# A change to a kernel

A Trainium2 kernel in Tile. Each change is traced through the code before it is run; then its result is given, and at the end why.

## The inputs

From the reference program:

~~~python
kernel_name = 'mk_sandwich_d2_jaxref_r8_be8f3e'
~~~

The reference program's inputs, by name, type and shape:

~~~text
L0_attn_x: float32 [4, 1024, 128]
L0_attn_Wqkv: float32 [384, 128]
L0_attn_Wout: float32 [128, 128]
L0_ffn_w_ln1: float32 [128]
L0_ffn_Wq: float32 [128, 1024]
L0_ffn_Wkva: float32 [128, 48]
L0_ffn_Wkvb: float32 [16, 512]
L0_ffn_Wo: float32 [1024, 128]
L0_ffn_w_ln2: float32 [128]
L0_ffn_Wgate: float32 [128, 8]
L0_ffn_expert_bias: float32 [8]
L0_ffn_Wg: float32 [8, 128, 64]
L0_ffn_Wu: float32 [8, 128, 64]
L0_ffn_Wd: float32 [8, 64, 128]
L0_ffn_sWg: float32 [1, 128, 64]
L0_ffn_sWu: float32 [1, 128, 64]
L0_ffn_sWd: float32 [1, 64, 128]
L1_attn_w_qkv: float32 [128, 384]
L1_ffn_U1: float32 [128, 32]
L1_ffn_V1: float32 [32, 512]
L1_ffn_b1: float32 [512]
L1_ffn_U2: float32 [512, 32]
L1_ffn_V2: float32 [32, 128]
L1_ffn_b2: float32 [128]
~~~

## The kernel

This version passes the check below. Parts that the changes do not touch are left out, as marked.

~~~python
import math
from collections import deque
from contextlib import ExitStack
import concourse.bass as bass
import concourse.tile as tile
from concourse import mybir
from concourse._compat import with_exitstack
from concourse.masks import make_identity
F32 = mybir.dt.float32
AF = mybir.ActivationFunctionType
ALU = mybir.AluOpType
AX = mybir.AxisListType
PSUM = bass.MemoryType.PSUM
P = 128
B, T, D = 4, 1024, 128
NT = T // P
H = 16
NG = 4
DK = 8
EPS = 1e-5
E, I = 8, 64
R = 16
NEG = -1e30
LEAST = -3e38
LIGHT = False
class Task:
    def __init__(self, gen, pieces=0):
        self.gen = gen
        self.left = pieces
        self.done = False
        self.ready = 0
    def piece(self, step=0):
        said = next(self.gen, self.gen)
        self.left = max(0, self.left - 1)
        if said is self.gen:
            self.done = True
            return True
        self.ready = step + (1 + said if said else 0 if said is LIGHT else 1)
        return said is LIGHT
    def finish(self):
        while not self.done:
            self.piece()
@with_exitstack
def sandwich(ctx: ExitStack, tc: tile.TileContext, a: dict, out: bass.AP):
    nc = tc.nc
    ET = mybir.EngineType
    ctx.enter_context(tc.manual_schedule(engines={ET.PE, ET.Activation, ET.DVE, ET.Pool, ET.SP}))
    const = ctx.enter_context(tc.tile_pool(name="const", bufs=1))
    pool1 = ctx.enter_context(tc.tile_pool(name="pool1", bufs=1))
# ... lines 50 to 55 stand in the diff
    def ctile(shape, name):
        return const.tile(shape, F32, tag=name, name=name)
    def load(shape, src, name):
        t = ctile(shape, name)
        nc.sync.dma_start(out=t, in_=src)
        return t
    def mtile(name):
        return ps_m.tile([P, 512], F32, tag="m", name=name)
    xs = []
    for b in range(B):
        xb = ctile([P, NT, D], f"x{b}")
        xs.append(xb)
        if b == 0:
            nc.sync.dma_start(out=xb, in_=a["L0_attn_x"][b].rearrange("(n p) d -> p n d", p=P))
    wqkv_n = pool2.tile([P, 4, D], F32, tag="ta", name="wqkv_n")
    nc.scalar.dma_start(out=wqkv_n[:, 0:3], in_=a["L0_attn_Wqkv"].rearrange("(s p) d -> p s d", p=P))
    nc.scalar.dma_start(out=wqkv_n[:, 3], in_=a["L0_attn_Wout"])
    for b in range(1, B):
        nc.sync.dma_start(out=xs[b], in_=a["L0_attn_x"][b].rearrange("(n p) d -> p n d", p=P))
    col = lambda v: v.rearrange("(p o) -> p o", o=1)
    stage = pool1.tile([P, 5 * 512], F32, tag="h", name="stage")
    wq = stage[:, 0 : H * 64]
    wkvb = stage[0:R, 1024 : 1024 + H * 32]
    wo_n = stage[:, 1536:2048].rearrange("p (g e) -> p g e", g=NG)
    w3_n = stage[:, 2048 : 2048 + 3 * D]
    nc.sync.dma_start(out=wq, in_=a["L0_ffn_Wq"])
    nc.sync.dma_start(out=wkvb, in_=a["L0_ffn_Wkvb"])
    wo_v = a["L0_ffn_Wo"].rearrange("(g j r) e -> j r g e", g=NG, j=4)
    for j in range(4):
        nc.sync.dma_start(out=wo_n[32 * j : 32 * j + 32], in_=wo_v[j, 0:32])
    nc.sync.dma_start(out=w3_n, in_=a["L1_attn_w_qkv"])
# ... lines 87 to 94 stand in the diff
    wu = load([P, E, I], a["L0_ffn_Wu"].rearrange("e c i -> c e i"), "wu")
    wd = load([P, E // 2, D], a["L0_ffn_Wd"].rearrange("(q w) i c -> (w i) q c", w=2), "wd")
    swg = load([P, I], a["L0_ffn_sWg"][0], "swg")
    swu = load([P, I], a["L0_ffn_sWu"][0], "swu")
    swd = load([I, D], a["L0_ffn_sWd"][0], "swd")
    u1 = load([P, 32], a["L1_ffn_U1"], "u1")
    v1 = load([32, 512], a["L1_ffn_V1"], "v1")
    b1 = load([P, 4], a["L1_ffn_b1"].rearrange("(f p) -> p f", p=P), "b1")
    u2 = load([P, 4, 32], a["L1_ffn_U2"].rearrange("(f p) r -> p f r", p=P), "u2")
    v2 = ctile([33, D], "v2")
    nc.sync.dma_start(out=v2[0:32], in_=a["L1_ffn_V2"])
    nc.sync.dma_start(out=v2[32:33], in_=a["L1_ffn_b2"].rearrange("(o c) -> o c", o=1))
    ident = ctile([P, P], "ident")
    make_identity(nc, ident)
    one_rows = ctile([P, 4], "one_rows")
    nc.gpsimd.memset(one_rows, 0.0)
    nc.gpsimd.affine_select(
        out=one_rows, in_=one_rows, compare_op=ALU.not_equal, fill=1.0, base=-DK, pattern=[[-32, 4]],
        channel_multiplier=1,
    )
    one_row = ctile([P, 1], "one_row")
    nc.vector.tensor_reduce(one_row, one_rows, AX.X, ALU.add)
    minus_half = ctile([P, NT], "minus_half")
    nc.gpsimd.memset(minus_half, -0.5)
    no_max = ctile([4, P], "no_max")
    nc.gpsimd.memset(no_max, 0.0)
    w1 = ctile([P, 4, D], "w1")
    psw = mtile("psw")
    for s in range(4):
        nc.tensor.transpose(psw[:, s * P : (s + 1) * P], wqkv_n[:, s, :], ident)
    nc.scalar.copy(w1.rearrange("p s e -> p (s e)"), psw)
# ... lines 126 to 135 stand in the diff
    def clear(t):
# ... lines 137 to 142 stand in the diff
            out=cmask, in_=cmask, compare_op=ALU.is_ge, fill=NEG, base=0, pattern=[[-1, P]], channel_multiplier=1
        )
        nc.gpsimd.memset(one_row2, 0.0)
        for j in range(2):
            nc.gpsimd.affine_select(
# ... lines 148 to 163 stand in the diff
        blocks = pool1.tile([P, NG, 4, R], F32, tag="attT", name="blocks")
        nc.gpsimd.memset(blocks, 0.0)
        psw = mtile("psw")
        for g in range(NG):
            nc.tensor.transpose(psw[:, R * g : R * g + R], wkvb[:, P * g : P * g + P], ident[0:R, 0:R])
        for j in range(4):
# ... lines 170 to 176 stand in the diff
        psw = mtile("psw")
        for g in range(NG):
# ... lines 179 to 193 stand in the diff
            nc.tensor.matmul(
                psw[64 * (g % 2) : 64 * (g % 2) + 64, (g // 2) * P : (g // 2 + 1) * P],
                lhsT=blocks[:, g].rearrange("p j c -> p (j c)"), rhs=wo_n[:, g, :], start=True, stop=True,
# ... lines 197 to 206 stand in the diff
        nc.vector.tensor_scalar(u2, u2, 0.5, None, ALU.mult)
        yield
    def stats(src, mv):
        for i in range(NT):
            st = pool3.tile([P, 6], F32, tag="st", name="st")
            nc.vector.bn_stats(st, src[:, i, :])
            nc.vector.bn_aggr(mv[:, i, :], st)
            if i % 2:
                yield LIGHT
    def new_stats():
        return pool4.tile([P, NT, 2], F32, tag="mv", name="mv")
    def inv_root(v, tag="rs"):
        rs = pool4.tile([P, NT], F32, tag=tag, name="rs")
# ... lines 220 to 241 stand in the diff
            yield LIGHT
    def transposed(dst, src, c, weight=None, at=None):
        ps = mtile("ps_t")
        for i in range(4):
            nc.tensor.transpose(ps[:, i * P : (i + 1) * P], src[:, 4 * c + i, :], ident)
        at = 512 * c if at is None else at
        cols = slice(at, at + 512)
        if weight is None:
            nc.scalar.copy(dst[:, cols], ps)
        else:
# ... lines 252 to 260 stand in the diff
            yield
    def project(packed, w, xT, copy):
        t = pool2.tile([P, T], F32, tag=f"packed{len(packed)}", name="packed")
        packed.append(t)
        for c in range(2):
            cols = slice(512 * c, 512 * c + 512)
            ps = mtile("ps_p")
            nc.tensor.matmul(ps, lhsT=w, rhs=xT[:, cols], start=True, stop=True)
            copy(t[:, cols], ps)
            yield
    def spread8(n, packed, g):
        t = strips[n % 3]
        for half, src in enumerate(packed):
            for j in range(4):
                nc.sync.dma_start(
# ... lines 276 to 293 stand in the diff
        yield 1
        ps = mtile("ps_n")
        nc.tensor.transpose(ps[0:16, 0:P], neg.rearrange("p q j -> p (q j)"), ident)
        nT = pool2.tile([16, P], F32, tag="nT", name="nT")
        nc.scalar.copy(nT, ps[0:16, 0:P])
        for q in range(4):
            at, j = slice((4 * h + q) * P, (4 * h + q + 1) * P), 4 * q
            for rows in places:
                n = rows.shape[0]
                nc.sync.dma_start(out=rows[:, at], in_=nT[j : j + n, :])
                j += n
        yield
    def out_projection(attT, w, c, evacuate):
        ps = mtile("ps_o")
        n = w.shape[1]
        for i in range(4):
            tok = slice(i * P, (i + 1) * P)
            for g in range(n):
                nc.tensor.matmul(
                    ps[:, i * P : (i + 1) * P], lhsT=attT[:, g, tok], rhs=w[:, g, :], start=g == 0, stop=g == n - 1
                )
        evacuate(c, ps.rearrange("p (i e) -> p i e", i=4))
    def to_tokens(num, dst, width):
        ps = mtile("ps_a")
        for i in range(4):
            nc.tensor.transpose(ps[:, i * P : (i + 1) * P], num[:, i * P : (i + 1) * P], ident)
        ps4 = ps.rearrange("p (i j r) -> p i j r", i=4, j=4)
        rec = pool2.tile([P, 4, 4], F32, tag="rec3", name="rec3")
        nc.vector.reciprocal(rec, ps4[:, :, :, width])
        nc.vector.tensor_tensor(
            dst.rearrange("p i (j d) -> p i j d", j=4), ps4[:, :, :, 0:width],
            rec.unsqueeze(3).to_broadcast([P, 4, 4, width]), ALU.mult,
        )
    class First:
# ... lines 328 to 353 stand in the diff
            if g == 0 and h == 0:
                self.att = pool2.tile([P, NT, D], F32, tag="y", name="att1")
            return self.att[:, 4 * h : 4 * h + 4, 32 * g : 32 * g + 32]
        def tail(self):
            b = self.b
            y = pool1.tile([P, NT, D], F32, tag="y1", name="y1")
# ... lines 360 to 391 stand in the diff
        def __init__(self, b):
            self.b = b
        def take_in(self):
            b = self.b
            self.att_free = False
            self.unit = {}
            mv = self.mv = pool3.tile([P, NT, 2], F32, tag="mv2", name="mv2")
            yield from stats(xs[b], mv)
            rs = self.rs = inv_root(mv[:, :, 1], "rs2")
            ms = pool2.tile([P, NT], F32, tag="ms", name="ms")
            nc.vector.tensor_tensor(ms, rs, rs, ALU.mult)
            nc.vector.tensor_tensor(ms, ms, mv[:, :, 1], ALU.mult)
# ... lines 404 to 411 stand in the diff
                transposed(self.xT, xr, c, wln1)
                yield
            self.v = pool2.tile([P, NT, 32], F32, tag="v2", name="v2l")
            nc.gpsimd.memset(self.v[:, :, R : R + 1], 1.0)
            nc.gpsimd.memset(self.v[:, :, R + 1 : 32], 0.0)
            ps = mtile("ps_v2")
            for kt in range(NT):
                nc.tensor.matmul(
                    ps[:, kt * R : (kt + 1) * R], lhsT=self.xT[:, kt * P : (kt + 1) * P], rhs=wkva[:, 0:R],
                    start=True, stop=True,
                )
            nc.scalar.copy(self.v[:, :, 0:R], ps[:, 0 : NT * R].rearrange("p (t c) -> p t c", t=NT))
            yield
# ... lines 425 to 437 stand in the diff
        def values(self, g, kt, j):
            return self.v[:, kt, :]
        def clip(self, o):
            pass
        def negate(self, g, h, mx):
# ... lines 443 to 464 stand in the diff
            yield from stats(x2, mv)
            ms = pool2.tile([P, NT], F32, tag="ms", name="ms")
            nc.vector.tensor_tensor(ms, mv[:, :, 0], mv[:, :, 0], ALU.mult)
# ... lines 468 to 474 stand in the diff
                transposed(xT, xr, c, wln2)
# ... lines 476 to 487 stand in the diff
                    )
                    th = pool2.tile([P, 512], F32, tag="ta", name="th")
                    nc.scalar.activation(th[0:n], pg[0:n], AF.Tanh, scale=0.5)
                    sg = pool2.tile([P, 512], F32, tag="tb", name="sg")
                    nc.vector.scalar_tensor_tensor(sg[0:n], th[0:n], 1.0, pg[0:n], ALU.add, ALU.mult)
                    yield
                    pu = mtile("pu")
                    nc.tensor.matmul(
                        pu[0:n], lhsT=both(wu) if pr < 4 else swu, rhs=xT[:, cols], start=True, stop=True
                    )
                    if pr == 4:
                        nc.vector.tensor_tensor(h[0:n, pr, :], sg[0:n], pu[0:n], ALU.mult)
# ... lines 500 to 510 stand in the diff
                    for pr in range(4):
                        nc.tensor.matmul(py[:, tok], lhsT=h[:, pr, tok], rhs=wd[:, pr, :], start=pr == 0, stop=False)
                    nc.tensor.matmul(py[:, tok], lhsT=h[0:I, 4, tok], rhs=swd, start=False, stop=True)
                t = slice(4 * c, 4 * c + 4)
                nc.vector.tensor_tensor(
                    x2[:, t, :], py.rearrange("p (i e) -> p i e", i=4), x2[:, t, :], ALU.add
                )
                yield
            yield from add_normed(b, x2)
    def gates(xT, combT):
        ps = mtile("ps_g")
        for i in range(NT):
            nc.tensor.matmul(
                ps[:, i * E : (i + 1) * E], lhsT=xT[:, i * P : (i + 1) * P], rhs=wgate, start=True, stop=True
            )
        g8 = lambda name: pool1.tile([P, NT, E], F32, tag=name, name=name)
        g1 = lambda name: pool1.tile([P, NT], F32, tag=name, name=name)
# ... lines 528 to 544 left out
        pr = g8("pr")
# ... lines 546 to 559 left out
        nc.vector.tensor_scalar(kept, rank, 1.5, 0.5, ALU.is_lt, ALU.mult)
        nc.vector.tensor_tensor(kept, kept, pr, ALU.mult)
        two = g1("two")
        nc.vector.tensor_reduce(two, kept, AX.X, ALU.add)
        nc.vector.tensor_scalar(two, two, 2.0, None, ALU.mult)
        rtwo = g1("rtwo")
        nc.vector.reciprocal(rtwo, two)
        comb = g8("comb")
        nc.vector.tensor_tensor(comb, kept, over(rtwo), ALU.mult)
        yield
        for c in range(2):
            ps = mtile("ps_ct")
            for i in range(4):
                nc.tensor.transpose(ps[0:E, i * P : (i + 1) * P], comb[:, 4 * c + i, :], ident)
            combT.append(pool2.tile([33, 512], F32, tag="pT", name="combT"))
# ... lines 575 to 583 stand in the diff
            yield from normed_transposed(self.b, self.xT, "xn")
# ... lines 585 to 590 stand in the diff
            t = spread8(n, self.packed, g)
            for j in range(4):
                nc.sync.dma_start(
# ... lines 594 to 612 stand in the diff
            return self.y[:, 4 * h : 4 * h + 4, 32 * g : 32 * g + 32]
# ... lines 614 to 619 stand in the diff
            y = pool1.tile([P, NT, D], F32, tag="y1", name="y4")
            for c in range(2):
                cols = slice(512 * c, 512 * c + 512)
                ps = mtile("ps_r")
                nc.tensor.matmul(ps[0:32, :], lhsT=u1, rhs=xT[:, cols], start=True, stop=True)
                pT = pool2.tile([33, 512], F32, tag="pT", name="pT")
                nc.scalar.copy(pT[0:32], ps[0:32, :])
                yield
                h = pool1.tile([P, 5, 512], F32, tag="h", name="h4")
                for f in range(4):
                    ph = mtile("ph")
                    nc.tensor.matmul(ph, lhsT=v1[:, f * P : (f + 1) * P], rhs=pT[0:32], start=True, stop=True)
                    xb = pool2.tile([P, 512], F32, tag="ta", name="xb")
                    nc.scalar.activation(xb, ph, AF.Identity, bias=b1[:, f : f + 1])
                    sq = pool2.tile([P, 512], F32, tag="tb", name="sq")
                    nc.scalar.activation(sq, ph, AF.Square, bias=b1[:, f : f + 1])
                    nc.gpsimd.tensor_scalar(sq, sq, 0.044715, 1.0, ALU.mult, ALU.add)
# ... lines 637 to 639 left out
                    nc.vector.scalar_tensor_tensor(h[:, f, :], sq, 1.0, xb, ALU.add, ALU.mult)
                    yield
                pq = mtile("pq")
                for f in range(4):
                    nc.tensor.matmul(pq[0:32, :], lhsT=u2[:, f, :], rhs=h[:, f, :], start=f == 0, stop=f == 3)
                qT = pool2.tile([33, 512], F32, tag="pT", name="qT4")
                nc.gpsimd.memset(qT[32:33, :], 1.0)
                nc.scalar.copy(qT[0:32, :], pq[0:32, :])
                yield
                po = mtile("po")
                for i in range(4):
                    tok = slice(i * P, (i + 1) * P)
                    nc.tensor.matmul(po[:, tok], lhsT=qT[:, tok], rhs=v2, start=True, stop=True)
                nc.scalar.copy(y[:, 4 * c : 4 * c + 4, :], po.rearrange("p (i e) -> p i e", i=4))
                yield
            yield from add_normed(b, y)
# ... lines 656 to 667 stand in the diff
    negated = {}
# ... lines 669 to 674 stand in the diff
                need_input(i // NG)
                prep[i].finish()
    def need_input(k):
        for i in range(k + 1):
            if not inputs[i].done:
                if i >= B:
                    need_tail(i - B)
                inputs[i].finish()
    def max_tiles(n):
        mx = {}
        for h in range(2):
            for qt in range(4 * h, 4 * h + 4):
                for c in range(h + 1):
                    for pp in (1, 0):
                        yield n, h, qt, c, pp, mx
    def max_step(n, h, qt, c, pp, mx):
        u, g = units[n]
        need_prep(n)
        if h not in mx:
            mx[h] = pool2.tile([P, 4, 2, 2, h + 1], F32, tag=f"mx{h}", name="mx")
        w = min(512, (qt + 1) * P - 512 * c)
        ps = ps_s.tile([P, 2, 512], F32, tag="s", name="ps_q")
# ... lines 697 to 709 left out
    def products(n, h, kt, state, pts, q0):
        u, g = units[n]
        last = 4 * h + 3
        if kt == 0:
            state["acc"] = ps_av.tile([P, 512], F32, tag="av", name="av")
        acc = state["acc"]
        for j in range(4):
            nc.tensor.matmul(
                acc[32 * j : 32 * j + 32, q0:512], lhsT=u.values(g, kt, j), rhs=pts[j // 2][:, j % 2, q0:512],
                start=kt == 0, stop=kt == last, tile_position=(0, 32 * j),
            )
        if kt == last:
            num = pool2.tile([P, 512], F32, tag="num", name="num")
            nc.scalar.copy(num, acc)
            def back():
                yield 1
# ... lines 726 to 737 stand in the diff
                tails[k] = Task(u.tail(), u.pieces[1])
                behind.append((24 * NG * (k + 2) - 6, tails[k]))
    def scores(n, h, kt, pps):
        u, g = units[n]
        q0 = max(0, kt * P - 512 * h)
        tiles = [ps_s.tile([P, 2, 512], F32, tag="s", name="ps_k") for pp in pps]
        for pp, ps in zip(pps, tiles):
            for jj in range(2):
                q, k = u.rows(g, pp, jj)
                nc.tensor.matmul(
                    ps[:, jj, q0:512], lhsT=k[:, kt * P : (kt + 1) * P], rhs=q[:, 512 * h + q0 : 512 * h + 512],
                    start=True, stop=True,
                )
# ... lines 751 to 757 stand in the diff
            nc.gpsimd.affine_select(
                out=pt[:, :, q0 : q0 + P], in_=pt[:, :, q0 : q0 + P], compare_op=ALU.is_ge, fill=0.0, base=0,
                pattern=[[0, 2], [1, P]], channel_multiplier=-1,
            )
        return pt
    def pick(at):
        while urgent and urgent[0].done:
            urgent.popleft()
        for t in urgent:
            if not t.done and t.ready <= at:
                return t, -1
# ... lines 769 to 775 stand in the diff
        while behind and behind[0][1].done:
            behind.popleft()
        if behind:
            found.append(behind[0])
        found = [(due - at - 1.4 * t.left, n, t) for n, (due, t) in enumerate(found) if t.ready <= at]
        if not found:
            return None, 0
        slack, n, t = min(found)
        return t, slack
    def other_work(at):
        light = 0
        while light < 2:
            t, slack = pick(at)
            if t is None:
                return
            if not t.piece(at):
                return
            light += 1
    maxima = deque(
# ... lines 795 to 802 stand in the diff
        need_prep(n)
        for h in range(2):
            if u.has_max and not negated[n, h].done:
                negated[n, h].finish()
            state = {}
            for kt in range(4 * h + 4):
                if not u.has_max:
# ... lines 810 to 816 stand in the diff
                            max_step(*maxima.popleft()[1])
                else:
                    pts = []
                    for pp in range(2):
                        (ps,), q0 = scores(n, h, kt, (pp,))
                        pts.append(weigh(n, h, kt, ps, q0))
                        if u.width == R:
# ... lines 824 to 831 stand in the diff
                waiting.append((n, h, kt, state, pts, q0))
    while waiting:
        products(*waiting.popleft())
    for t in urgent:
        t.finish()
    for due, t in behind:
        t.finish()
_INS = [
# ... lines 840 to 844 left out
def _rope_tables(np):
    freqs = np.float32(1.0) / np.float32(100000.0) ** (np.arange(0, 32, 2, dtype=np.float32) / np.float32(32))
    ang = np.outer(freqs, np.arange(T, dtype=np.float32)).astype(np.float32)
    cos, sin = np.ones((2, 64, T), np.float32), np.zeros((2, 64, T), np.float32)
# ... lines 849 to 870 left out
~~~

## The check

Each version is built for the chip and then run in the instruction-level simulator with its race detector on. The run must end, and the outputs must be finite and agree with the reference within bounds. A version can fail by a data race, a semaphore race, a deadlock, NaN or inf, wrong values, a read of memory that it has not written, or a refusal by the build. The simulator fills memory that was never written with NaN and refuses most reads of bytes that still belong to an earlier tile. Tile gives a tile its slot at its first write; tiles of one tag take their slots in the order in which the code first writes them, while other ready work may be reordered; a deadlock over slots is found when the kernel is built.

## Change 1, to the kernel above

~~~diff
--- before.py
+++ after.py
@@ -50,6 +50,7 @@
     pool2 = ctx.enter_context(tc.tile_pool(name="pool2", bufs=2))
     pool3 = ctx.enter_context(tc.tile_pool(name="pool3", bufs=3))
     pool4 = ctx.enter_context(tc.tile_pool(name="pool4", bufs=4))
+    pool6 = ctx.enter_context(tc.tile_pool(name="pool6", bufs=6))
     ps_s = ctx.enter_context(tc.tile_pool(name="ps_s", bufs=3, space=PSUM))
     ps_av = ctx.enter_context(tc.tile_pool(name="ps_av", bufs=1, space=PSUM))
     ps_m = ctx.enter_context(tc.tile_pool(name="ps_m", bufs=1, space=PSUM))
@@ -87,8 +88,10 @@
     wkva = load([P, 48], a["L0_ffn_Wkva"], "wkva")
     wln1 = load([P, 1], col(a["L0_ffn_w_ln1"]), "wln1")
     wln2 = load([P, 1], col(a["L0_ffn_w_ln2"]), "wln2")
-    cos = load([P, T], a["rope_cos"], "cos")
-    sin = load([P, T], a["rope_sin"], "sin")
+    cos, sin = ctile([P, T], "cos"), ctile([P, T], "sin")
+    for j in range(4):
+        nc.sync.dma_start(out=cos[32 * j : 32 * j + 32], in_=a["rope_cos"][32:64])
+        nc.sync.dma_start(out=sin[32 * j : 32 * j + 32], in_=a["rope_sin"][32:64])
     wgate = load([P, E], a["L0_ffn_Wgate"], "wgate")
     ebias = load([P, E], a["L0_ffn_expert_bias"].partition_broadcast(P), "ebias")
     wg = load([P, E, I], a["L0_ffn_Wg"].rearrange("e c i -> c e i"), "wg")
@@ -126,10 +129,11 @@
     cmask = ctile([P, P], "cmask")
     one_row2 = ctile([P, 1], "one_row2")
     tri = ctile([P, E, E], "tri")
-    e_sel = ctile([E, E, I], "e_sel")
-    w2q = ctile([P, H, 64], "w2q")
+    w2l = ctile([P, H, R], "w2l")
+    w2r = ctile([P, H, 32], "w2r")
     w2o = ctile([P, 2, D], "w2o")
-    wkr = ctile([P, 2, 64], "wkr")
+    wkl = ctile([P, 2, 64], "wkl")
+    wkr = ctile([P, 2, 32], "wkr")
     w3 = ctile([P, 3, D], "w3")
     swapped = [ctile([P, 512], f"swapped{i}") for i in range(2)]
     strips = [ctile([P, 2, T], f"strips{i}") for i in range(3)]
@@ -137,6 +141,13 @@
         nc.gpsimd.memset(t, 0.0)
         nc.gpsimd.tensor_tensor(t[:, 1], t[:, 1], one_row.to_broadcast([P, T]), ALU.add)
     clear(strips[0])
+    vs = [ctile([P, NT, H * (DK + 1) + 32 - DK - 1], f"vals{i}") for i in range(2)]
+    def by_head(v, t):
+        return v[:, t, 0 : H * (DK + 1)].rearrange("p t (h d) -> p t h d", h=H)
+    def ones_behind(v):
+        nc.gpsimd.memset(v, 0.0)
+        for t in range(2):
+            nc.gpsimd.memset(by_head(v, slice(4 * t, 4 * t + 4))[:, :, :, DK : DK + 1], 1.0)
     def prepare_weights():
         nc.gpsimd.memset(cmask, 0.0)
         nc.gpsimd.affine_select(
@@ -148,16 +159,9 @@
                 out=one_row2, in_=one_row2, compare_op=ALU.not_equal, fill=1.0, base=-64 * j - R, pattern=[[0, 1]],
                 channel_multiplier=1,
             )
-        for t in swapped:
-            nc.gpsimd.memset(t, 0.0)
         nc.gpsimd.memset(tri, 1.0)
         nc.gpsimd.affine_select(
             out=tri, in_=tri, compare_op=ALU.is_gt, fill=0.0, base=0, pattern=[[1, E], [-1, E]], channel_multiplier=0
-        )
-        nc.gpsimd.memset(e_sel, 0.0)
-        nc.gpsimd.affine_select(
-            out=e_sel, in_=e_sel, compare_op=ALU.not_equal, fill=1.0, base=0, pattern=[[-1, E], [0, I]],
-            channel_multiplier=1,
         )
         yield
         wq_h = wq.rearrange("p (h r) -> p h r", h=H)
@@ -170,7 +174,7 @@
             rows = slice(32 * j, 32 * j + 32)
             nc.vector.tensor_copy(blocks[rows, :, j, :], psw[rows, 0 : NG * R].rearrange("p (g c) -> p g c", g=NG))
         yield
-        wqn_T = pool1.tile([P, NG, P], F32, tag="att", name="wqn_T")
+        wqn_T = pool1.tile([P, NG, P], F32, tag="y1", name="wqn_T")
         wqn = pool2.tile([P, NG, P], F32, tag="ta", name="wqn")
         for g in range(NG):
             nc.gpsimd.tensor_copy(wqn[:, g].rearrange("p (j r) -> p j r", j=4), wq_h[:, 4 * g : 4 * g + 4, 0:32])
@@ -179,15 +183,14 @@
             nc.tensor.transpose(psw[:, g * P : (g + 1) * P], wqn[:, g], ident)
         nc.vector.tensor_copy(wqn_T.rearrange("p g x -> p (g x)"), psw)
         yield
-        nc.gpsimd.memset(w2q, 0.0)
-        nc.gpsimd.tensor_copy(w2q[:, :, 32:64], wq_h[:, :, 32:64])
+        nc.gpsimd.tensor_copy(w2r, wq_h[:, :, 32:64])
         psw = mtile("psw")
         for g in range(NG):
             nc.tensor.matmul(
                 psw[:, 64 * g : 64 * g + 64], lhsT=wqn_T[:, g, :], rhs=blocks[:, g].rearrange("p j c -> p (j c)"),
                 start=True, stop=True,
             )
-        nc.vector.tensor_copy(w2q[:, :, 0:R], psw[:, 0 : H * R].rearrange("p (h c) -> p h c", h=H))
+        nc.vector.tensor_copy(w2l.rearrange("p h c -> p (h c)"), psw[:, 0 : H * R])
         yield
         psw = mtile("psw")
         for g in range(NG):
@@ -197,10 +200,10 @@
             )
         nc.vector.tensor_copy(w2o.rearrange("p s e -> p (s e)"), psw[:, 0 : 2 * D])
         yield
-        nc.gpsimd.memset(wkr, 0.0)
+        nc.gpsimd.memset(wkl, 0.0)
         for j in range(2):
-            nc.gpsimd.tensor_copy(wkr[:, j, 0:R], wkva[:, 0:R])
-            nc.gpsimd.tensor_copy(wkr[:, j, 32:64], wkva[:, 16:48])
+            nc.gpsimd.tensor_copy(wkl[:, j, 0:R], wkva[:, 0:R])
+            nc.gpsimd.tensor_copy(wkr[:, j], wkva[:, 16:48])
         yield
         nc.gpsimd.tensor_copy(w3.rearrange("p s e -> p (s e)"), w3_n)
         nc.vector.tensor_scalar(swd, swd, 0.5, None, ALU.mult)
@@ -220,22 +223,30 @@
         nc.vector.tensor_scalar(rs, v, EPS, None, ALU.add)
         nc.gpsimd.tensor_tensor(rs, rs, minus_half, ALU.pow)
         return rs
-    def by_token(dst, src, t, op):
-        for c in range(2):
-            half = slice(4 * c, 4 * c + 4)
-            nc.gpsimd.tensor_tensor(
-                dst[:, half], src[:, half], t[:, half].unsqueeze(2).to_broadcast([P, 4, D]), op
-            )
-            yield LIGHT
-    def normed(dst, src):
+    def scaled(dst, src, rs, mean=None, on_act=True):
+        nb = None
+        if mean is not None and on_act:
+            nb = pool4.tile([P, NT], F32, tag="nb", name="nb")
+            nc.vector.scalar_tensor_tensor(nb, mean, -1.0, rs, ALU.mult, ALU.mult)
+        for i in range(NT):
+            o, x, r = dst[:, i, :], src[:, i, :], rs[:, i : i + 1]
+            if not on_act:
+                nc.vector.tensor_scalar(o, x, mean[:, i : i + 1], r, ALU.subtract, ALU.mult)
+            elif mean is None:
+                nc.scalar.activation(o, x, AF.Copy, scale=r)
+            else:
+                nc.scalar.activation(o, x, AF.Identity, bias=nb[:, i : i + 1], scale=r)
+            if i % 4 == 3:
+                yield LIGHT
+    def normed(dst, src, on_act=True):
         mv = new_stats()
         yield from stats(src, mv)
         rs = inv_root(mv[:, :, 1])
-        yield from by_token(dst, src, mv[:, :, 0], ALU.subtract)
-        yield from by_token(dst, dst, rs, ALU.mult)
-    def add_normed(b, y):
+        yield 1
+        yield from scaled(dst, src, rs, mv[:, :, 0], on_act)
+    def add_normed(b, y, on_act=True):
         t = pool1.tile([P, NT, D], F32, tag="xm", name="ynorm")
-        yield from normed(t, y)
+        yield from normed(t, y, on_act)
         for c in range(2):
             half = slice(4 * c, 4 * c + 4)
             nc.gpsimd.tensor_tensor(xs[b][:, half], xs[b][:, half], t[:, half], ALU.add)
@@ -252,9 +263,9 @@
             nc.scalar.activation(dst[:, cols], ps, AF.Copy, scale=weight)
     def new_xT(name, tag="xT"):
         return pool2.tile([P, T], F32, tag=tag, name=name)
-    def normed_transposed(b, xT, tag):
+    def normed_transposed(b, xT, tag, on_act=True):
         xn = pool1.tile([P, NT, D], F32, tag=tag, name="xn")
-        yield from normed(xn, xs[b])
+        yield from normed(xn, xs[b], on_act)
         yield 1
         for c in range(2):
             transposed(xT, xn, c)
@@ -276,18 +287,19 @@
                     out=t[32 * j : 32 * j + DK, half, :], in_=src[32 * g + DK * j : 32 * g + DK * j + DK, :]
                 )
         return t
-    def values8(xT, w, g, copy):
-        v = pool3.tile([P, NT, 4, 32], F32, tag="v", name="v")
-        nc.gpsimd.memset(v[:, :, :, DK : DK + 1], 1.0)
-        nc.gpsimd.memset(v[:, :, :, DK + 1 : 32], 0.0)
-        ps = mtile("ps_v")
-        for kt in range(NT):
-            nc.tensor.matmul(
-                ps[:, kt * 32 : (kt + 1) * 32], lhsT=xT[:, kt * P : (kt + 1) * P], rhs=w[:, 32 * g : 32 * g + 32],
-                start=True, stop=True,
+    def values8(v, xT, w, copy):
+        for c in range(2):
+            ps = mtile("ps_v")
+            for i in range(4):
+                tok = slice((4 * c + i) * P, (4 * c + i + 1) * P)
+                nc.tensor.matmul(ps[:, i * P : (i + 1) * P], lhsT=xT[:, tok], rhs=w, start=True, stop=True)
+            copy(
+                by_head(v, slice(4 * c, 4 * c + 4))[:, :, :, 0:DK],
+                ps.rearrange("p (t h d) -> p t h d", t=4, h=H),
             )
-        copy(v[:, :, :, 0:DK], ps[:, 0 : NT * 32].rearrange("p (t j d) -> p t j d", t=NT, j=4))
-        return v
+            yield
+    def head8(v, kt, h):
+        return v[:, kt, (DK + 1) * h : (DK + 1) * h + 32]
     def negated_rows(mx, h, places):
         neg = pool2.tile([P, 4, 4], F32, tag="neg", name="neg")
         nc.vector.tensor_reduce(neg, mx.rearrange("p t a j c -> p t (a j) c"), AX.X, ALU.max, negate=True)
@@ -328,26 +340,29 @@
         width, has_max, scale, pieces = DK, False, float(1.0 / math.sqrt(DK)), (15, 14)
         def __init__(self, b):
             self.b = b
+            self.att_free = False
         def take_in(self):
             self.xT = new_xT("xT1")
             self.unit = {}
-            yield from normed_transposed(self.b, self.xT, "xn")
+            yield from normed_transposed(self.b, self.xT, "xn", on_act=False)
             self.packed = []
             for s in range(2):
                 yield from project(self.packed, w1[:, s], self.xT, nc.vector.tensor_copy)
+            self.v = vs[self.b % 2]
+            if self.b < 2:
+                ones_behind(self.v)
+            yield from values8(self.v, self.xT, w1[:, 2], nc.vector.tensor_copy)
         def prepare(self, g, n):
             if 0 < n < 3:
                 clear(strips[n])
-            t = spread8(n, self.packed, g)
-            v = values8(self.xT, w1[:, 2], g, nc.vector.tensor_copy)
-            self.unit[g] = t, v
-            yield
+            self.unit[g] = spread8(n, self.packed, g)
+            yield LIGHT
         def rows(self, g, pp, jj):
-            t, v = self.unit[g]
+            t = self.unit[g]
             r = slice(32 * (2 * pp + jj), 32 * (2 * pp + jj) + 32)
             return t[r, 0], t[r, 1]
         def values(self, g, kt, j):
-            return self.unit[g][1][:, kt, j, :]
+            return head8(self.v, kt, 4 * g + j)
         def clip(self, o):
             nc.vector.tensor_scalar(o, o, float(math.exp(10.0)), float(math.exp(-10.0)), ALU.min, ALU.max)
         def result(self, g, h):
@@ -360,32 +375,29 @@
             for c in range(2):
                 attT = pool1.tile([P, 1, 512], F32, tag="attT", name="att1T")
                 transposed(attT[:, 0], self.att, c, at=0)
+                self.att_free = c == 1
                 yield
                 out_projection(attT, w1[:, 3:4], c, lambda c, ps: nc.vector.tensor_copy(y[:, 4 * c : 4 * c + 4, :], ps))
                 yield
-            yield from add_normed(b, y)
+            yield from add_normed(b, y, on_act=False)
     def roped(dst, w, xT):
+        n = w.shape[1]
         parts = []
         for c in range(2):
             cols = slice(512 * c, 512 * c + 512)
             pa = mtile("pa")
-            nc.tensor.matmul(pa, lhsT=w, rhs=xT[:, cols], start=True, stop=True)
-            ra = pool2.tile([P, 512], F32, tag="ra", name="ra")
-            nc.vector.tensor_tensor(ra, pa, cos[:, cols], ALU.mult)
+            nc.tensor.matmul(pa[0:n], lhsT=w, rhs=xT[:, cols], start=True, stop=True)
+            nc.vector.tensor_tensor(dst[0:n, cols], pa[0:n], cos[0:n, cols], ALU.mult)
             rb = pool2.tile([P, 512], F32, tag="rb", name="rb")
-            nc.scalar.copy(rb, pa)
-            for j in range(2):
-                for o in range(2):
-                    nc.sync.dma_start(
-                        out=swapped[c][64 * j + 32 + o : 64 * j + 64 : 2, :],
-                        in_=rb[64 * j + 33 - o : 64 * j + 64 : 2, :],
-                    )
-            parts.append((cols, ra, rb))
+            nc.scalar.copy(rb[0:n], pa[0:n])
+            for o in range(2):
+                nc.sync.dma_start(out=swapped[c][o:n:2, :], in_=rb[1 - o : n : 2, :])
+            parts.append((cols, rb))
             yield
         yield 1
-        for c, (cols, ra, rb) in enumerate(parts):
-            nc.gpsimd.tensor_tensor(rb, swapped[c], sin[:, cols], ALU.mult)
-            nc.gpsimd.tensor_tensor(dst[:, cols], ra, rb, ALU.add)
+        for c, (cols, rb) in enumerate(parts):
+            nc.gpsimd.tensor_tensor(rb[0:n], swapped[c][0:n], sin[0:n, cols], ALU.mult)
+            nc.gpsimd.tensor_tensor(dst[0:n, cols], dst[0:n, cols], rb[0:n], ALU.add)
             yield LIGHT
     class Second:
         width, has_max, scale, pieces = R, True, 0.125, (16, 70)
@@ -404,8 +416,8 @@
             r2 = inv_root(ms)
             nc.vector.tensor_tensor(r2, r2, rs, ALU.mult)
             xr = pool1.tile([P, NT, D], F32, tag="xn", name="xr")
-            yield from by_token(xr, xs[b], mv[:, :, 0], ALU.subtract)
-            yield from by_token(xr, xr, r2, ALU.mult)
+            yield 1
+            yield from scaled(xr, xs[b], r2, mv[:, :, 0])
             yield 1
             self.xT = new_xT("xT2")
             for c in range(2):
@@ -425,13 +437,41 @@
         def prepare(self, g, n):
             if g == 0:
                 self.kT = pool2.tile([P, T], F32, tag="packed0", name="kT2")
-                yield from roped(self.kT, wkr.rearrange("p j r -> p (j r)"), self.xT)
-                nc.gpsimd.tensor_tensor(self.kT, self.kT, one_row2.to_broadcast([P, T]), ALU.add)
+                for c in range(2):
+                    cols = slice(512 * c, 512 * c + 512)
+                    ps = mtile("ps_l")
+                    nc.tensor.matmul(
+                        ps, lhsT=wkl.rearrange("p j r -> p (j r)"), rhs=self.xT[:, cols], start=True, stop=True
+                    )
+                    nc.scalar.activation(self.kT[:, cols], ps, AF.Identity, bias=one_row2)
+                    yield
+                rp = pool2.tile([P, T], F32, tag="packed1", name="rpk")
+                yield from roped(rp, wkr.rearrange("p j r -> p (j r)"), self.xT)
+                yield 2
+                for j in range(2):
+                    nc.sync.dma_start(out=self.kT[64 * j + 32 : 64 * j + 64], in_=rp[32 * j : 32 * j + 32])
             t = self.unit[g] = strips[n % 3]
-            for pp in range(2):
-                pair = 2 * g + pp
-                w = w2q[:, 2 * pair : 2 * pair + 2].rearrange("p h r -> p (h r)")
-                yield from roped(t[:, pp], w, self.xT)
+            if g % 2 == 0:
+                lat = self.lat = pool1.tile([P, T], F32, tag="lat", name="lat")
+                w = w2l[:, 4 * g : 4 * g + 8].rearrange("p h r -> p (h r)")
+                for c in range(2):
+                    cols = slice(512 * c, 512 * c + 512)
+                    ps = mtile("ps_l")
+                    nc.tensor.matmul(ps, lhsT=w, rhs=self.xT[:, cols], start=True, stop=True)
+                    nc.scalar.copy(lat[:, cols], ps)
+                    yield
+            rp = pool2.tile([P, T], F32, tag="packed1", name="rp")
+            yield from roped(rp, w2r[:, 4 * g : 4 * g + 4].rearrange("p h r -> p (h r)"), self.xT)
+            yield 2
+            nc.sync.dma_start(
+                out=t[R:P:64].rearrange("o s (q c) -> o (s q) c", q=NT),
+                in_=no_max[0:2].unsqueeze(1).to_broadcast([2, 2 * NT, P]),
+            )
+            for j in range(4):
+                pp, at, h = j // 2, 64 * (j % 2), 4 * (g % 2) + j
+                nc.sync.dma_start(out=t[at : at + R, pp, :], in_=self.lat[R * h : R * h + R, :])
+                nc.sync.dma_start(out=t[at + 32 : at + 64, pp, :], in_=rp[32 * j : 32 * j + 32, :])
+            yield LIGHT
         def rows(self, g, pp, jj):
             r = slice(64 * jj, 64 * jj + 64)
             return self.unit[g][r, pp], self.kT[r]
@@ -443,22 +483,21 @@
             return negated_rows(mx, h, [self.unit[g][R:P:64, pp] for pp in range(2)])
         def result(self, g, h):
             if g == 0 and h == 0:
-                self.att = pool1.tile([P, NT, H * R], F32, tag="att", name="att")
-            return self.att[:, 4 * h : 4 * h + 4, 64 * g : 64 * g + 64]
+                self.att = [pool2.tile([P, 4, H * R], F32, tag="y", name=f"att2{c}") for c in range(2)]
+            return self.att[h][:, :, 64 * g : 64 * g + 64]
         def tail(self):
             b = self.b
             x2 = pool1.tile([P, NT, D], F32, tag="y1", name="x2")
-            yield from by_token(x2, xs[b], self.mv[:, :, 0], ALU.subtract)
-            yield from by_token(x2, x2, self.rs, ALU.mult)
+            yield from scaled(x2, xs[b], self.rs, self.mv[:, :, 0])
             def residual(c, ps):
                 t = slice(4 * c, 4 * c + 4)
                 nc.vector.tensor_tensor(x2[:, t, :], ps, x2[:, t, :], ALU.add)
             for c in range(2):
                 attT = pool1.tile([P, 2, 512], F32, tag="attT", name="attT2")
                 for s in range(2):
-                    transposed(attT[:, s], self.att[:, :, s * P : (s + 1) * P], c, at=0)
+                    transposed(attT[:, s], self.att[c][:, :, s * P : (s + 1) * P], 0, at=0)
+                    self.att_free = c == 1 and s == 1
                     yield
-                self.att_free = c == 1
                 out_projection(attT, w2o, c, residual)
                 yield
             mv = new_stats()
@@ -468,7 +507,8 @@
             nc.vector.tensor_tensor(ms, ms, mv[:, :, 1], ALU.add)
             rs = inv_root(ms)
             xr = pool1.tile([P, NT, D], F32, tag="xm", name="xr2")
-            yield from by_token(xr, x2, rs, ALU.mult)
+            yield 1
+            yield from scaled(xr, x2, rs)
             yield 1
             xT = pool1.tile([P, T], F32, tag="xT4", name="xTe")
             for c in range(2):
@@ -476,12 +516,21 @@
                 yield
             combT = []
             yield from gates(xT, combT)
+            yield 1
             for c in range(2):
                 cols = slice(512 * c, 512 * c + 512)
                 h = pool1.tile([P, 5, 512], F32, tag="h", name="h")
                 for pr in range(5):
                     n = P if pr < 4 else I
                     both = lambda w: w[:, 2 * pr : 2 * pr + 2].rearrange("p e i -> p (e i)")
+                    if pr < 4:
+                        share = pool2.tile([P, 512], F32, tag="share", name="share")
+                        for w in range(2):
+                            e = 2 * pr + w
+                            nc.sync.dma_start(
+                                out=share[64 * w : 64 * w + 64, :],
+                                in_=combT[c][e : e + 1].unsqueeze(1).to_broadcast([1, 64, 512]),
+                            )
                     pg = mtile("pg")
                     nc.tensor.matmul(
                         pg[0:n], lhsT=both(wg) if pr < 4 else swg, rhs=xT[:, cols], start=True, stop=True
@@ -500,11 +549,9 @@
                     else:
                         gu = pool2.tile([P, 512], F32, tag="ta", name="gu")
                         nc.vector.tensor_tensor(gu, sg, pu, ALU.mult)
-                        yield
-                        pc = mtile("pc")
-                        nc.tensor.matmul(pc, lhsT=both(e_sel), rhs=combT[c][0:E], start=True, stop=True)
-                        nc.vector.tensor_tensor(h[:, pr, :], gu, pc, ALU.mult)
+                        nc.gpsimd.tensor_tensor(h[:, pr, :], gu, share, ALU.mult)
                     yield
+                yield 1
                 py = mtile("py")
                 for i in range(4):
                     tok = slice(i * P, (i + 1) * P)
@@ -575,9 +622,10 @@
             nc.scalar.copy(combT[c][0:E], ps[0:E, :])
             yield
     class Third:
-        width, has_max, scale, pieces = DK, True, float(1.0 / math.sqrt(DK)), (15, 60)
+        width, has_max, scale, pieces = DK, True, float(1.0 / math.sqrt(DK)), (17, 60)
         def __init__(self, b):
             self.b = b
+            self.att_free = False
         def take_in(self):
             self.unit = {}
             self.xT = new_xT("xT3")
@@ -585,6 +633,8 @@
             self.packed = []
             for s in range(2):
                 yield from project(self.packed, w3[:, s], self.xT, nc.scalar.copy)
+            self.v = vs[self.b % 2]
+            yield from values8(self.v, self.xT, w3[:, 2], nc.scalar.copy)
         def prepare(self, g, n):
             if n < 2 * B * NG + 3:
                 clear(strips[n % 3])
@@ -594,19 +644,18 @@
                     out=t[32 * j + DK : 32 * j + DK + 1, 0].rearrange("o (q c) -> o q c", q=NT),
                     in_=no_max[j : j + 1].unsqueeze(1).to_broadcast([1, NT, P]),
                 )
-            v = values8(self.xT, w3[:, 2], g, nc.scalar.copy)
-            self.unit[g] = t, v
-            yield
+            self.unit[g] = t
+            yield LIGHT
         def rows(self, g, pp, jj):
-            t, v = self.unit[g]
+            t = self.unit[g]
             r = slice(32 * (2 * pp + jj), 32 * (2 * pp + jj) + 32)
             return t[r, 0], t[r, 1]
         def values(self, g, kt, j):
-            return self.unit[g][1][:, kt, j, :]
+            return head8(self.v, kt, 4 * g + j)
         def clip(self, o):
             pass
         def negate(self, g, h, mx):
-            return negated_rows(mx, h, [self.unit[g][0][DK:P:32, 0]])
+            return negated_rows(mx, h, [self.unit[g][DK:P:32, 0]])
         def result(self, g, h):
             if g == 0 and h == 0:
                 self.y = pool2.tile([P, NT, D], F32, tag="y", name="y3")
@@ -614,6 +663,7 @@
         def tail(self):
             b = self.b
             yield from add_normed(b, self.y)
+            self.att_free = True
             yield 1
             xT = pool1.tile([P, T], F32, tag="xT4", name="xT4")
             yield from normed_transposed(b, xT, "xm")
@@ -656,12 +706,12 @@
             nc.sync.dma_start(out=out[b].rearrange("(n p) d -> p n d", p=P), in_=xs[b])
             yield
     LEAD = 22
-    EARLY = 42
+    EARLY = 46
     layers = [[L(b) for b in range(B)] for L in (First, Second, Third)]
     units = [(layer[b], g) for layer in layers for b in range(B) for g in range(NG)]
     stages = [u for layer in layers for u in layer]
     inputs = [Task(u.take_in(), u.pieces[0]) for u in stages]
-    prep = [Task(u.prepare(g, n), 10 if u.width == R else 1) for n, (u, g) in enumerate(units)]
+    prep = [Task(u.prepare(g, n), (12, 4, 6, 4)[g] if u.width == R else 1) for n, (u, g) in enumerate(units)]
     tails = [None] * len(stages)
     urgent, behind = deque(), deque()
     behind.append((150, Task(prepare_weights(), 7)))
@@ -669,6 +719,11 @@
     def need_tail(k):
         while tails[k] is None or not tails[k].done:
             behind.popleft()[1].finish()
+    def need_free(k):
+        while not stages[k].att_free:
+            behind[0][1].piece()
+            if behind[0][1].done:
+                behind.popleft()
     def need_prep(n):
         for i in range(n + 1):
             if not prep[i].done:
@@ -726,12 +781,10 @@
                 to_tokens(num, u.result(g, h), u.width)
             k = n // NG
             if g == 0 and h == 0 and k > 0:
-                if u.width != R and k > 1:
-                    need_tail(k - 2)
-                elif u.width == R and stages[k - 1].width == R:
-                    need_tail(k - 2)
-                    while not stages[k - 1].att_free:
-                        tails[k - 1].piece()
+                if u.width == R or stages[k - 1].width == R:
+                    need_free(k - 1)
+                elif k > 1:
+                    need_free(k - 2)
             urgent.append(Task(back()))
             if g == NG - 1 and h == 1:
                 urgent[-1].finish()
@@ -751,7 +804,7 @@
         return tiles, q0
     def weigh(n, h, kt, ps, q0):
         u, g = units[n]
-        pt = pool4.tile([P, 2, 512], F32, tag="pt", name="pt")
+        pt = pool6.tile([P, 2, 512], F32, tag="pt", name="pt")
         nc.scalar.activation(pt[:, :, q0:512], ps[:, :, q0:512], AF.Exp, scale=u.scale)
         u.clip(pt[:, :, q0:512])
         if kt >= 4 * h:
@@ -769,7 +822,7 @@
         found = []
         i = next((i for i, t in enumerate(prep) if not t.done), None)
         if i is not None and inputs[i // NG].done and at >= 24 * i - EARLY:
-            found.append((24 * i - (LEAD if units[i][0].has_max else 0) - 3, prep[i]))
+            found.append((24 * i - (LEAD if units[i][0].has_max else 0) - 10, prep[i]))
         k = next((k for k, t in enumerate(inputs) if not t.done), None)
         if k is not None and at >= 24 * NG * (k - 1) and (k < B or tails[k - B] and tails[k - B].done):
             found.append((24 * NG * k - (LEAD + 22 if stages[k].has_max else 8), inputs[k]))
@@ -795,8 +848,8 @@
         (24 * n + i, m) for n in range(len(units)) if units[n][0].has_max for i, m in enumerate(max_tiles(n))
     )
     waiting = deque()
-    def next_products():
-        if waiting:
+    def next_products(keep):
+        if len(waiting) > keep:
             products(*waiting.popleft())
     at = 0
     for n, (u, g) in enumerate(units):
@@ -810,7 +863,7 @@
                     (a0, a1), q0 = scores(n, h, kt, (0, 1))
                     other_work(at)
                     pts = [weigh(n, h, kt, ps, q0) for ps in (a0, a1)]
-                    next_products()
+                    next_products(1)
                     for _ in range(2):
                         at += 1
                         if maxima and maxima[0][0] <= at + LEAD:
@@ -824,8 +877,8 @@
                             other_work(at)
                         if maxima and maxima[0][0] <= at + LEAD:
                             max_step(*maxima.popleft()[1])
-                        if pp == 0:
-                            next_products()
+                        if pp == 1:
+                            next_products(0)
                         if u.width != R:
                             other_work(at)
                         at += 1
~~~

### Trace

1. The hunks, in order.
- `pool6`: `pt` goes from 4 to 6 slots; products are now delayed by one step.
- `cos`, `sin`: four DMAs each, from `rope_cos[32:64]` and `rope_sin[32:64]`.
- `e_sel`, `w2q` removed; `w2l`, `w2r`, `wkl` and a narrower `wkr` added.
- New `vs`, `by_head`, `ones_behind`; `values8` rewritten; `head8` added.
- The memset of `swapped` is removed; `wqn_T` moves to tag `y1`.
- `by_token` becomes `scaled`, on ScalarE or VectorE.
- `roped` works on `n` rows, with a full pair swap.
- `Second.prepare`: `kT` through ScalarE, new `lat` and `rp`, DMAs into `strips`.
- `Second.att` becomes two tiles of tag `y`; `share` is filled by broadcast DMA.
- `att_free`, `need_free`, `next_products(keep)` and the scheduling constants.

2. SBUF growth per partition.
- Added: `pt` 2 × 4096 = 8192; `vs` 2 × 8 × 167 × 4 = 10688; `lat` 4096; `share` 4096; `nb` 128; `wkr` 256. Sum 27456.
- Removed: `v` 3 × 4096 = 12288; `att` 8192; `ra` 4096; `e_sel` 2048; `w2q` 4096 against `w2l` + `w2r` 3072, saving 1024. Sum 27648.
- The net is about −190 bytes. The new `att2` tiles are 4 × 256 × 4 = 4096 bytes, the size tag `y` already has. PSUM stays at 6 + 1 + 1 = 8 banks.

3. Is `swapped` read unwritten without its memset? For n = 64, `swapped[c][o:n:2]` with o = 0 and 1 covers rows 0..63, and the read is `swapped[c][0:n]`. For n = 128 all rows are written. The source `rb[1 - o : n : 2]` lies inside `rb[0:n]`, which ScalarE has just copied. Every row read is written in the same call.

4. Rope tables. `wkr` gives n = 2 × 32 = 64 and `w2r[:, 4g:4g+4]` gives n = 128, so each 32-row group needs the 32 rope rows. The old layout put rope features at rows 32:64 of each 64-row head, which is the slice `rope_cos[32:64]`. All GpSimd and VectorE operands in `roped` start at partition 0.

5. Values layout. Row width is 16 × 9 + 32 − 8 − 1 = 167. `head8` for h = 15 reads 135:167, the exact end. `ones_behind` zeroes the whole tile, sets column 8 of each head to 1, and runs for b = 0 and 1, once for each of `vs[0]` and `vs[1]`. `values8` rewrites only columns 0:8 of each head. Window columns 9..31 hold finite values of later heads and land in `acc` rows that `to_tokens` never reads: it takes `0:width` and `width`.

6. Can a `vs` tile be rewritten before its products are traced? Stage k writes `vs[b % 2]`, which stage k−2 reads. `inputs[k]` is eligible at `at >= 96(k − 1)`. The last products of stage k−2 are traced one or two steps after that. `values8` is the last piece of `take_in`, after roughly a dozen pieces taken about one per step, so it comes later than those products. For Third b = 0, the previous reader of `vs[0]` is First b = 2, far behind.

7. Second's strips. The rows of `t[:, pp]`, per 64-row block:
- 0:16 come from `lat[R*h : R*h+R]`, with h = 4(g % 2) + j in 0..7 of the 8 heads projected at even g.
- Row 16 is zeroed from `no_max[0:2]`; `(s q)` merges because s steps 1024 = 8 × 128.
- 32:64 come from `rp`.
- Rows 17..31 are no longer written. Are they stale or NaN? `strips` are constant tiles that `clear` zeroed, and First left finite data and ones in them.
- `kT` rows 17..31 are the products of zero `wkl` columns plus `one_row2`, which is 1 only at rows 16 and 80. Those rows are therefore 0 and the stale rows contribute nothing.
- `kT` rows 32:64 and 96:128 are overwritten by DMA from `rp`, ordered as a write after a write.
- Third clears each strip for n = 32..34.

8. Slots of `lat` and `packed1`. `lat` has one slot, written at g = 0 and g = 2. Its readers are the DMAs of prepare g and g + 1, traced earlier because `prep` runs in order. For `packed1`, each `rp` is read within its own prepare. Third's `project` could be traced during stage 7, and two slots must then hold its tile and one `rp`. Its long-lived tile takes one slot and the successive `rp` tiles rotate through the other, each freed by readers traced before the next write.

9. Tag `y`, two slots.
- Second b = 0 (k = 4) needs both slots. `need_free(3)` advances `behind` until `att_free` of First b = 3, set after the second `transposed` read. Tail 2 stands earlier in `behind`, so it has finished.
- `tails[k − 1]` is appended when the products of (g = 3, h = 1, kt = 7) are popped. The queue is FIFO, so this precedes (g = 0, h = 0, kt = 3) of stage k, and `behind[0]` exists.
- k = 8: `need_free(7)` frees both `att2` tiles.
- k = 9: `need_free(7)` holds already, and `y3` takes the second slot.
- k = 10: `need_free(8)` sets the flag after `add_normed(b, self.y)`, the last read.
- `back()` allocates later still, so no write waits on a reader traced after it.

10. Slots of `pt`. In First, step kt writes two tiles while two entries wait (four tiles), then pops one: six live against six slots. In the other branch, taken by itself, one entry would wait while two new tiles are written, and be popped at pp == 1: four live. At the First-to-Second boundary two entries wait, two tiles are written (six), and `next_products(0)` pops one. A lag of two entries then persists at six tiles, which still fits. `acc` has one slot, and its copy to `num` precedes the next kt == 0 products.

11. Tag `y1` for `wqn_T`. `prepare_weights` is first in `behind`, so it finishes, readers included, before tail 0 writes `y1`.

12. `scaled`. `AF.Copy` with a pointer scale is the form already used in `transposed`. `Identity` takes bias `nb` = −mean × rs, giving rs·x − mean·rs. The VectorE form has two fp32 pointer scalars, which meets the same-dtype rule in the Trainium skill, "DVE: scalar operands, raw-bit mode, write accounting and state across instructions".

13. `share`. The source has one partition in dim 0 and a zero-step dim of 64; the destination covers 64 partitions and names each element once. The Trainium skill, "DMA: Bandwidth & Descriptors", allows a source to repeat. Both halves are written before `gpsimd.tensor_tensor(h[:, pr, :], gu, share, ...)`, whose operands are all SBUF from partition 0. Rows e = 2pr + w match the old `both(e_sel)` order. Whether the builder pairs shapes [64, 512] and [1, 64, 512], the Trainium skill does not say.

14. Weighing. No printed line yields a certain fault. The residual risks are a builder refusal of the `share` DMA shape, then a slot deadlock on `packed1` or `pt`. The riskiest new access is the read of unwritten strip rows 17..31, closed by `nc.gpsimd.memset(wkl, 0.0)` together with `clear`. The forecast is a pass.

Verdict before the run: it passes the check (chance of passing: 62 in 100).

### Result

The version passed the check. It also gave the right result on a Trainium2 chip.

## Why change 1 passed

A near version deadlocked:

~~~text
DeadlockException: Deadlock detected!
Tile v1_186 (needed by I-673, InstTensorCopy from kernel.py::298) is waiting for a slot of tag 'v1' (without tag= or offset=, a tile's tag is its name) of pool 'const' (bufs=1); all of that tag's slots are held by v1_137.
Tile ps_v_690 (needed by I-691, InstMatmult from kernel.py::297) is waiting for a slot of tag 'm' of pool 'ps_m' (bufs=1); all of that tag's slots are held by ps_v_668.
If the tiles on a line above must be live at the same time, raise bufs= for their tag or give some of them another tag.
  line 917, in kernel: with tile.TileContext(nc) as tc:
~~~

From that version to this one (the hunks that bear on the fault; 7 others are left out):

~~~diff
--- before.py
+++ after.py
@@ -142,5 +142,5 @@
         nc.gpsimd.tensor_tensor(t[:, 1], t[:, 1], one_row.to_broadcast([P, T]), ALU.add)
     clear(strips[0])
-    vs = [ctile([P, NT, H * (DK + 1) + 32 - DK - 1], f"v{i}") for i in range(2)]
+    vs = [ctile([P, NT, H * (DK + 1) + 32 - DK - 1], f"vals{i}") for i in range(2)]
     def by_head(v, t):
         return v[:, t, 0 : H * (DK + 1)].rearrange("p t (h d) -> p t h d", h=H)
@@ -165,5 +164,4 @@
             out=tri, in_=tri, compare_op=ALU.is_gt, fill=0.0, base=0, pattern=[[1, E], [-1, E]], channel_multiplier=0
         )
-        ones_behind(vs[1])
         yield
         wq_h = wq.rearrange("p (h r) -> p h r", h=H)
@@ -352,4 +350,6 @@
                 yield from project(self.packed, w1[:, s], self.xT, nc.vector.tensor_copy)
             self.v = vs[self.b % 2]
+            if self.b < 2:
+                ones_behind(self.v)
             yield from values8(self.v, self.xT, w1[:, 2], nc.vector.tensor_copy)
         def prepare(self, g, n):
~~~

The exposed place is the tag of the new `vs` tiles. `ctile` passes `tag=name` into `const`, which has `bufs=1`. The rule comes from the code and the message: tiles of one tag share that tag's slots, so two that are live together deadlock on one slot.

The near version named them `f"v{i}"`, so `vs[1]` had tag `v1`, like `v1 = load([32, 512], a["L1_ffn_V1"], "v1")`.
- `v1_137`, likely that weight, holds the slot until `lhsT=v1[:, f * P : (f + 1) * P]` in `Third.tail`.
- `v1_186`, likely `vs[1]`, waits at I-673, likely the `values8` copy for First b = 1.
- That copy cannot free `ps_v_668`, so I-691 gets no slot of `m`. `Third.tail` needs `mtile` too, which closes the cycle.

The build found it, so no program existed. `f"vals{i}"` matches no other printed `const` tag and closes it. The load of `v1` stands in both versions; here no other printed tile shares its tag.

The message names a copy, not a memset, as needing the tile. So `ones_behind(vs[1])` in `prepare_weights` likely came after the values were written and would have zeroed them (not run). Here `if self.b < 2: ones_behind(self.v)` directly precedes `values8`.

The trace in hindsight. One clause of step 5 is false: `to_tokens` does read those rows, since its transposes take all 128 rows of `num`; only the `reciprocal` and the multiply leave them out, and the rows are written and finite. The deciding line went unchecked: no step compared `vals0` and `vals1` with the tags already in `const`, and step 14 named the `share` DMA, a slot deadlock on `packed1` or `pt`, and strip rows 17..31 as the risks. Step 5 covered the initialisation of both `vs` tiles; steps 8 to 11 counted slots of other tags. The sums recount: 27456 added, 27648 removed, width 167, six `pt` tiles.

Step 4 rested on left-out lines of `_rope_tables`. Step 6 rested on an estimate, "roughly a dozen pieces".

The result settles the doubts of steps 4 and 14: the builder accepts the `share` shapes, `packed1` and `pt` do not deadlock, and the rope slice gives right values, on the chip as well.

To carry over. When a change adds tiles to a `bufs=1` pool through a helper that uses the name as tag, expand every generated name and compare it with the tags already in that pool. When a long-lived tile gets a one-time memset, check that the memset is traced before the first data write.
